# A change to a kernel

A Trainium2 kernel in raw Bass. Each change is traced through the code before it is run; then its result is given, and at the end why.

## The inputs

From the reference program:

~~~python
kernel_name = 'mk_seq_preln_d1_jaxref_r4_826e3a'
_drawn_inputs = setup_inputs
def setup_inputs(seed: int=0):
    np.random.seed(seed)
    _w = jnp.asarray
    def _L0_attn_setup():
        import jax, jax.numpy as jnp
        import numpy as np
        import math
        B, N, E, D = (4, 2048, 256, 64)
        key = jax.random.key(seed)
        kx, kq, kk, kv, ko = jax.random.split(key, 5)
        x = jax.random.normal(kx, (B, N, E), dtype=jnp.float32)
        wq = jnp.sign(jax.random.normal(kq, (D, E), dtype=jnp.float32)) / math.sqrt(E)
        wk = jnp.sign(jax.random.normal(kk, (D, E), dtype=jnp.float32)) / math.sqrt(E)
        wv = jnp.sign(jax.random.normal(kv, (D, E), dtype=jnp.float32)) / math.sqrt(E)
        wo = jnp.sign(jax.random.normal(ko, (E, D), dtype=jnp.float32)) / math.sqrt(D)
        return {'x': x, 'wq': wq, 'wk': wk, 'wv': wv, 'wo': wo}
    _L0_attn_in = _L0_attn_setup()
    def _L0_ffn_setup():
        import jax, jax.numpy as jnp
        import numpy as np
        import math
        BETA = 0.9
        THRESHOLD = 1.0
        NUM_STEPS = 5
        ALPHA = 2.0
        @jax.custom_vjp
        def spike_fn(u):
            return (u > 0).astype(u.dtype)
        def _spike_fwd(u):
            return (spike_fn(u), u)
        def _spike_bwd(u, g):
            s = jnp.pi / 2.0 * ALPHA * u
            return (g * (ALPHA / 2.0) / (1.0 + s * s),)
        spike_fn.defvjp(_spike_fwd, _spike_bwd)
        key = jax.random.key(seed)
        k1, k2, k3 = jax.random.split(key, 3)
        n_embd = 256
        x = jax.random.normal(k1, (4, 512, n_embd), dtype=jnp.float32)
        W_fc = jax.random.normal(k2, (4 * n_embd, n_embd), dtype=jnp.float32) / math.sqrt(n_embd)
        W_proj = jax.random.normal(k3, (n_embd, 4 * n_embd), dtype=jnp.float32) / math.sqrt(4 * n_embd)
        return {'x': x, 'W_fc': W_fc, 'W_proj': W_proj}
    _L0_ffn_in = _L0_ffn_setup()
    _d = {'L0_attn_x': _L0_attn_in['x'], 'L0_attn_wq': _L0_attn_in['wq'], 'L0_attn_wk': _L0_attn_in['wk'], 'L0_attn_wv': _L0_attn_in['wv'], 'L0_attn_wo': _L0_attn_in['wo'], 'L0_ffn_W_fc': _L0_ffn_in['W_fc'], 'L0_ffn_W_proj': _L0_ffn_in['W_proj']}
    _x0 = _d['L0_attn_x']
    _d['L0_attn_x'] = jax.random.normal(jax.random.fold_in(jax.random.key(seed), 1), (8, 1024, 256), dtype=_x0.dtype)
    del _x0
    return _d
def setup_inputs(seed=0):
    import zlib
    import numpy as np
    out = dict(_drawn_inputs(seed))
    spreads = {}
    factors = {}
    for name, (base, spread) in spreads.items():
        noise = np.random.default_rng([zlib.crc32(name.encode()), seed]).standard_normal(out[name].shape)
        drawn = base * np.exp(spread * noise) if base else spread * noise
        out[name] = jnp.asarray(drawn.astype(out[name].dtype))
    for name, factor in factors.items():
        out[name] = (out[name] * factor).astype(out[name].dtype)
    return out
~~~

## The kernel

This version passes the check below. Parts that the changes do not touch are left out, as marked.

~~~python
import concourse.bass as bass
from concourse import mybir
from contextlib import ExitStack
import math
import numpy as np
BATCHES, SEQ, EMB, HEAD, HID = 8, 1024, 256, 64, 1024
P = 128
GROUP = 512
TILES = GROUP // P
GROUPS = BATCHES * SEQ // GROUP
PER_BATCH = SEQ // GROUP
EC = EMB // P
FC = HID // P
GE = TILES * EMB
RING = 4
EPS = 1e-5
ATT_SCALE = math.sqrt(3.0 / HEAD)
BETA, THRESHOLD, NUM_STEPS = 0.9, 1.0, 5
UNROLL = 4
# ... lines 20 to 22 left out
def spike_counts(y):
    y, one = np.float32(y), np.float32(1.0)
    mem, count = np.float32(0.0), 0
    for _ in range(NUM_STEPS):
        reset = one if mem > np.float32(THRESHOLD) else np.float32(0.0)
        mem = np.float32(np.float32(np.float32(BETA) * mem) + y) - reset * np.float32(THRESHOLD)
        count += int(mem > np.float32(THRESHOLD))
    return count
def spike_thresholds():
    found = []
    for n in range(1, NUM_STEPS + 1):
        low, high = (int(np.float32(v).view(np.int32)) for v in (0.01, 4.0))
        while high - low > 1:
            mid = (low + high) // 2
            if spike_counts(np.int32(mid).view(np.float32)) >= n:
                high = mid
            else:
# ... lines 40 to 50 stand in the diff
            return ctx.enter_context(nc.sbuf_tensor(name, shape, dt))
        def bank(name):
            return ctx.enter_context(nc.psum_tensor(name, [P, 512], f32))
        def sem(name):
            return ctx.enter_context(nc.semaphore(name))
        wkv_raw = sb("wkv_raw", [P, EC * 2 * HEAD])
        wqq_raw = sb("wqq_raw", [P, EC * 2 * HEAD])
        wo2 = sb("wo2", [P, EMB])
        wkv_h, wkv_l = (sb(f"wkv_{s}", [P, EC, 2 * HEAD], f32r) for s in "hl")
        wqq_h, wqq_l = (sb(f"wqq_{s}", [P, EC, 2 * HEAD], f32r) for s in "hl")
# ... lines 61 to 74 stand in the diff
        eo_h, eo_l = (sb(f"eo_{s}", [P, EMB], f32r) for s in "hl")
        relu = sb("relu", [P, 2, GROUP])
        hid = sb("hid", [P, 4, GROUP])
        hid_h, hid_l = (sb(f"hid_{s}", [P, 2, FC, GROUP], f32r) for s in "hl")
        wup_raw = hid[:, :, :].rearrange("p s n -> p (s n)")
        wdn_raw = x1[:, 2:4, :].rearrange("p s n -> p (s n)")
        cnt = sb("cnt", [P, 2, 2, EMB])
        credit = sb("credit", [P, 1 + RING + 2])
# ... lines 83 to 97 stand in the diff
            return {0: work_ps[1], 2: y_ps[1]}.get(n, work_ps[0]) if isinstance(r, int) else work_ps[0]
        def kv_bank(r, n):
# ... lines 100 to 109 stand in the diff
        wdn_high, wdn_ready = sem("wdn_high"), sem("wdn_ready")
        stats_done = [sem(f"stats{n}_done") for n in (1, 2)]
# ... lines 112 to 123 stand in the diff
        att_done, x1_ready = sem("att_done"), sem("x1_ready")
        up_done, relu_done, hid_done = sem("up_done"), sem("relu_done"), sem("hid_done")
        hid_high, hid_ready = sem("hid_high"), sem("hid_ready")
        y_done, count_step, out_ready = sem("y_done"), sem("count_step"), sem("out_ready")
        last_y_done, last_step = sem("last_y_done"), sem("last_step")
        y_free = sem("y_free")
        def counted(r, first, per_round):
            assert first > 0 or isinstance(r, int), first
            return r * per_round + first
        def upto(r, n, per=1, plus=0):
            return counted(r, per * n + plus, per * UNROLL)
        def upto_batches(r, n):
# ... lines 136 to 141 stand in the diff
            with eng.Fori(0, LOOPS) as r:
                for j in range(UNROLL):
                    step(r, FIRST + j)
            for i in range(LAST, GROUPS + 1):
                step(0, i)
        def there(r, n):
            return not isinstance(r, int) or 0 <= n < GROUPS
        def is_first(r, i):
            return isinstance(r, int) and i == 0
        def is_last(r, n):
            return isinstance(r, int) and n == GROUPS - 1
        def lane(r, n, which):
            return 1 if isinstance(r, int) and n == 1 else which
# ... lines 155 to 157 left out
        @block.sync
        def _(sp):
            def load(r, n):
# ... lines 161 to 166 stand in the diff
            def store_last(first, end):
                sp.wait_ge(last_step, end * (NUM_STEPS + 1))
                n, cols = GROUPS - 1, slice(first * EMB, end * EMB)
                sp.dma_start(out_d[n, :, cols], x1[:, n % RING, cols]).then_inc(x1_free[n % RING], 16)
# ... lines 171 to 189 stand in the diff
            with sp.Fori(0, loops) as r:
                for j in range(UNROLL):
                    step(r, FIRST + j)
            for i in range(FIRST + UNROLL * loops, GROUPS):
# ... lines 194 to 197 left out
            for n, s in enumerate(x1_free):
                sp.wait_ge(s, 16 * (GROUPS // RING + 1 + 2 * (n == (GROUPS - 1) % RING)))
# ... lines 200 to 205 stand in the diff
                                    pattern=[[-1, P]], channel_multiplier=1).then_inc(ident_ready, 1)
            pool.wait_ge(half_ready, 1)
# ... lines 208 to 220 stand in the diff
                                        ALU.subtract).then_inc(hid_ready, 1)
            def step(r, i):
                for c in range(FC):
                    if c == 1 and there(r, i + 3):
                        inverse_deviation(r, i + 3, 0)
                    if c == 4 and there(r, i + 1):
# ... lines 227 to 233 stand in the diff
            low_half_of_weights(wdn_high, wdn_raw, wdn_h, wdn_l, wdn_ready, 0)
            low_half_of_weights(wdn_high, wdn_raw, wdn_h, wdn_l, wdn_ready, 1)
            inverse_deviation(0, 2, 0)
            inverse_deviation(0, 0, 1)
# ... lines 238 to 245 stand in the diff
                chunks = slice(h * high.shape[1] // 2, (h + 1) * high.shape[1] // 2)
                nc.scalar.activation(high[:, chunks, :], raw.rearrange("p (k n) -> p k n", k=high.shape[1])[:, chunks, :],
                                     ACT.Copy).then_inc(out_high, 1)
            def rectify(r, i, c):
# ... lines 250 to 252 left out
                nc.scalar.activation(relu[:, c % 2, :], hid_ps[c % 2][:, :], ACT.Relu).then_inc(relu_done, 1)
# ... lines 254 to 258 left out
            def high_half(r, i, c):
                act.wait_ge(hid_done, upto(r, i, FC, c + 1))
                nc.scalar.activation(hid_h[:, i % 2, c, :], hid[:, c % 4, :], ACT.Copy).then_inc(hid_high, 1)
            def kvT_out(r, n):
                act.wait_ge(kvT_done, upto(r, n + 1))
                if there(r, n - 1):
# ... lines 265 to 274 stand in the diff
                act.wait_ge(q_done, upto(r, n + 1))
                if there(r, n - 2):
                    act.wait_ge(att_done, upto(r, n - 1))
                nc.scalar.activation(qT[:, n % 2, :], q_bank(r, n)[:, :], ACT.Copy).then_inc(q_high, 1)
            def energy_first_half(r, n):
# ... lines 280 to 282 left out
                nc.scalar.activation(energy_half[:, :], e_ps[:, 0:HEAD], ACT.Copy, scale=ATT_SCALE)\
                    .then_inc(energy_out, 1)
            def eo_high_half(r, n):
                act.wait_ge(eo_done, upto_batches(r, n + 1))
# ... lines 287 to 301 stand in the diff
                    nc.scalar.activation(x2T_h[:, n % 2, k, :], turn2_banks(r, n)[k][:, :], ACT.Copy).then_inc(x2T_high, 1)
            def first_step():
                for c in range(FC):
                    rectify(0, 0, c)
                    if c:
# ... lines 307 to 320 stand in the diff
                high_half(0, 0, FC - 1)
                kv_high_half(0, 3)
            def step(r, i):
                if is_first(r, i):
                    first_step()
                    return
                for c in range(FC):
# ... lines 328 to 334 left out
                    if there(r, i + 2) and closes_batch(i + 2):
                        if c == 1:
                            energy_first_half(r, i + 2)
# ... lines 338 to 344 stand in the diff
                        x2T_high_half(r, i + 1)
                if there(r, i):
# ... lines 347 to 357 stand in the diff
            kvT_out(0, 1)
            kv_high_half(0, 1)
            half_of_columns(w_loaded["up"], wup_raw, wup_h, wup_high, 1)
            energy_first_half(0, PER_BATCH - 1)
            q_high_half(0, 1)
            eo_high_half(0, PER_BATCH - 1)
            half_of_columns(w_loaded["down"], wdn_raw, wdn_h, wdn_high, 0)
            half_of_columns(w_loaded["down"], wdn_raw, wdn_h, wdn_high, 1)
            x2T_high_half(0, 0)
            steps(act, step)
        @block.vector
        def _(dve):
            def as_f32(half):
                return half.bitcast(f32)
            nc.vector.memset(credit[:, 0:1], 0.0).then_inc(y_free, 2)
            for n, s in enumerate(x1_free):
                nc.vector.memset(credit[:, 1 + n:2 + n], 0.0).then_inc(s, 16)
            def low_half_of_weights(out_high, raw, high, low, ready):
# ... lines 376 to 393 stand in the diff
                    last = nc.vector.bn_stats(stat[b][:, t, :], (xs, x1)[which][:, n % RING, t * EMB:(t + 1) * EMB])
                last.then_inc(stats_done[which], 1)
                dve.wait_ge(stats_done[which], upto(r, n + 1))
                nc.vector.memset(credit[:, 1 + RING + which:2 + RING + which], 0.0)
                for t in range(TILES):
                    last = nc.vector.bn_aggr(mv[b][:, t, :], stat[b][:, t, :])
                last.then_inc(aggregated[which], 1)
# ... lines 401 to 435 stand in the diff
                    last = nc.vector.tensor_tensor(x2T_l[:, n % 2, k, :], turn2_banks(r, n)[k][:, :],
                                                   as_f32(x2T_h[:, n % 2, k, :]), ALU.subtract)
                last.then_inc(x2T_ready, 1)
            def q_low_half(r, n):
                dve.wait_ge(q_high, upto(r, n + 1))
                nc.vector.tensor_tensor(qT[HEAD:P, n % 2, :], q_bank(r, n)[HEAD:P, :],
                                        as_f32(qT[HEAD:P, n % 2, :]), ALU.subtract).then_inc(q_ready, 1)
            def energy_sum(r, n):
# ... lines 444 to 446 left out
                for twice in range(2):
                    last = nc.vector.scalar_tensor_tensor(energy[:, twice, :], e_ps[:, HEAD:P], ATT_SCALE,
                                                          energy_half[:, :], ALU.mult, ALU.add)
                last.then_inc(energy_ready, 1)
# ... lines 451 to 456 left out
            def spikes(r, n, pair, ops):
                for o in ops:
# ... lines 459 to 461 left out
                    cols = slice((2 * pair + a) * EMB, (2 * pair + a + 1) * EMB)
# ... lines 463 to 479 left out
            def last_spikes(t):
                cols = slice(t * EMB, (t + 1) * EMB)
# ... lines 482 to 484 left out
                dve.wait_ge(out_ready, 2 * (GROUPS - 1))
                nc.vector.tensor_scalar(acc, y, THETA[0], None, ALU.is_gt).then_inc(last_step, 1)
                for level in range(1, NUM_STEPS):
                    dve.wait_ge(last_step, t * (NUM_STEPS + 1) + level)
                    nc.vector.scalar_tensor_tensor(acc, y, THETA[level], acc, ALU.is_gt, ALU.add)\
                        .then_inc(last_step, 1)
                dve.wait_ge(last_step, t * (NUM_STEPS + 1) + NUM_STEPS)
                nc.vector.scalar_tensor_tensor(mine, acc, 1.0 / NUM_STEPS, mine, ALU.mult, ALU.add)\
                    .then_inc(last_step, 1)
            def first_moments(r, n):
                if isinstance(r, int) and n == 0:
                    dve.wait_ge(first_pair_loaded, 16)
                else:
# ... lines 498 to 514 stand in the diff
                    first_step()
                    return
                if there(r, i + 3):
                    first_moments(r, i + 3)
                if there(r, i + 2):
# ... lines 520 to 534 stand in the diff
                    return
# ... lines 536 to 568 stand in the diff
        def _(pe):
            mm = nc.tensor.matmul
            pe.wait_ge(ident_ready, 1)
            def three(dst, a, b, start, stop):
                mm(dst, a[0], b[0], start=start, stop=False)
                mm(dst, a[0], b[1], start=False, stop=False)
                return mm(dst, a[1], b[0], start=False, stop=stop)
            def keep_warm(rounds, idle=y_ps[1]):
# ... lines 577 to 615 stand in the diff
                for t in range(TILES):
                    cols = slice(t * P, (t + 1) * P)
                    last = nc.tensor.transpose(kv_bank(r, n)[:, cols], kvT[:, cols], ident[:, :])
# ... lines 619 to 631 stand in the diff
                if not closes_batch(n):
                    if there(r, n - PER_BATCH):
                        pe.wait_ge(eo_ready, upto_batches(r, n))
                for t in range(TILES):
                    flat = [kv[:, t, s, :, :].rearrange("p h d -> p (h d)") for s in range(2)]
                    last = mm(e_ps[:, 0:P], flat[1], flat[0], start=(t == 0 and not closes_batch(n)),
                              stop=(t == TILES - 1 and closes_batch(n)))
                last.then_inc(energy_done, 1)
            def energy_times_wo(r, n):
                pe.wait_ge(energy_ready, upto_batches(r, n + 1))
                if isinstance(r, int) and n == PER_BATCH - 1:
                    pe.wait_ge(w_loaded["o"], 16)
                mm(e_ps[:, 0:EMB], energy[:, :, :].rearrange("p t d -> p (t d)"), wo2[:, :],
                   start=True, stop=True).then_inc(eo_done, 1)
            def attend(r, n):
                pe.wait_ge(eo_ready, upto_batches(r, n + PER_BATCH))
                pe.wait_ge(q_ready, upto(r, n + 2 if there(r, n + 1) and not (isinstance(r, int) and n == 1) else n + 1))
                for t in range(TILES):
# ... lines 650 to 652 left out
                    last = mm(dst, q, eo_l[:, :], start=False, stop=True)
                last.then_inc(att_done, 1)
            def project_up(r, i, c):
                if c == 0:
                    pe.wait_ge(x2T_ready, upto(r, i + 1))
# ... lines 658 to 661 left out
                for k in range(EC):
                    cols = slice(c * P, (c + 1) * P)
                    last = three(hid_ps[c % 2][:, :], (wup_h[:, k, cols], wup_l[:, k, cols]),
                                 (x2T_h[:, i % 2, k, :], x2T_l[:, i % 2, k, :]), k == 0, k == EC - 1)
                last.then_inc(up_done, 1)
            def project_down(r, n, c):
# ... lines 668 to 675 left out
                cols = slice(t * P, (t + 1) * P)
                for f in range(half * FC // 2, (half + 1) * FC // 2):
                    last = three(dst, (hid_h[:, n % 2, f, cols], hid_l[:, n % 2, f, cols]),
                                 (wdn_h[:, f, :], wdn_l[:, f, :]), f == 0, f == FC - 1)
                if c % 4 == 3:
                    last.then_inc(y_done, 1)
            def last_project_down(t, halves):
                cols = slice(t * P, (t + 1) * P)
                for half in halves:
                    pe.wait_ge(hid_ready, (GROUPS - 1) * FC + (half + 1) * FC // 2)
                    for f in range(half * FC // 2, (half + 1) * FC // 2):
                        last = three(last_banks[t][:, 0:EMB], (hid_h[:, (GROUPS - 1) % 2, f, cols],
                                                               hid_l[:, (GROUPS - 1) % 2, f, cols]),
                                     (wdn_h[:, f, :], wdn_l[:, f, :]), f == 0, f == FC - 1)
                if 1 in halves:
                    last.then_inc(last_y_done, 1)
# ... lines 692 to 699 stand in the diff
                        project_kv(0, 2)
                    if c == 3:
# ... lines 702 to 708 stand in the diff
                        turn_second(0, 1)
                    if c == 7:
                        turn_kv(0, 3)
            def step(r, i):
                if is_first(r, i):
# ... lines 714 to 723 left out
                for c in range(FC):
# ... lines 725 to 728 left out
                    if c == 0 and there(r, i + 2):
                        project_q(r, i + 2)
                    if c == 1 and there(r, i + 2):
                        energy_sum(r, i + 2)
                    if c == 2 and there(r, i + 2) and closes_batch(i + 2):
# ... lines 734 to 766 stand in the diff
    from concourse.bass_utils import run_bass_kernel_spmd
    def chunks(w):
        rows, n = w.shape
        return np.ascontiguousarray(w.reshape(rows // P, P, n).transpose(1, 0, 2).reshape(P, -1))
    x, wq, wk, wv, wo, w_fc, w_proj = (np.asarray(a) for a in (
# ... lines 772 to 777 stand in the diff
        "w_up": chunks(w_fc.T),
        "w_down": chunks(w_proj.T),
# ... lines 780 to 783 left out
    out = nc.dram_tensor("out_dram", (BATCHES * SEQ, EMB), mybir.dt.float32, kind="ExternalOutput").ap()
    build(nc, *args, out)
    r = run_bass_kernel_spmd(nc, [{f"{n}_dram": a for n, a in arrays.items()}], core_ids=[0])
    return r.results[0]["out_dram"].reshape(BATCHES, SEQ, EMB)
~~~

## The check

Each version is built for the chip and then run in the instruction-level simulator with its race detector on. The run must end, and the outputs must be finite and agree with the reference within bounds. A version can fail by a data race, a semaphore race, a deadlock, NaN or inf, wrong values, a read of memory that it has not written, or a refusal by the build. The simulator fills memory that was never written with NaN and refuses most reads of bytes that still belong to an earlier tile. The race detector takes semaphore waits and drains, with what follows from them, as order. Queue order serves between TensorE's matmuls and transposes, except in the row-tile case below; on another engine it does not order a compute instruction's write after an earlier compute instruction's read, whatever the distance. It also counts as data races, when nothing orders them, two engines on one PSUM bank and 32-partition quadrant, reads included; two matmuls from different row tiles of one tiling mode into one bank and quadrant; and two Pool instructions in which different Q7 cores both read or both write the same 16 partitions, the cores being counted from each operand's start partition. A wait on an engine's compute instruction covers its earlier compute instructions. Most reads of SBUF or PSUM bytes last written under another tensor's name are refused, padding included.

## Change 1, to the kernel above

~~~diff
--- before.py
+++ after.py
@@ -40,11 +40,12 @@
                 low = mid
         found.append(float(np.int32(low).view(np.float32)))
     return found
-def build(nc, x, w_kv, w_qq, w_o, w_up, w_down, out):
+def build(nc, x, x_turned, w_kv, w_qq, w_o, w_up, w_down, out):
     f32, f32r = mybir.dt.float32, mybir.dt.float32r
     ACT, ALU = mybir.ActivationFunctionType, mybir.AluOpType
     THETA = spike_thresholds()
     x_d = x.rearrange("(g p t) e -> g p (t e)", p=P, t=TILES)
+    xT_d = x_turned.rearrange("(g p) n -> g p n", p=P)
     out_d = out.rearrange("(g p t) e -> g p (t e)", p=P, t=TILES)
     with ExitStack() as ctx:
         def sb(name, shape, dt=f32):
@@ -61,14 +62,16 @@
         wup_h, wup_l = (sb(f"wup_{s}", [P, EC, HID], f32r) for s in "hl")
         wdn_h, wdn_l = (sb(f"wdn_{s}", [P, FC, EMB], f32r) for s in "hl")
         ident = sb("ident", [P, P])
+        averager = sb("averager", [P, P])
         xs = sb("xs", [P, RING, GE])
         x1 = sb("x1", [P, RING, GE])
-        xn = sb("xn", [P, GE])
         x2n = sb("x2n", [P, GE])
-        xnT_h, xnT_l = (sb(f"xnT_{s}", [P, 2, EC, GROUP], f32r) for s in "hl")
+        xT_h, xT_l = (sb(f"xT_{s}", [P, 2, EC, GROUP], f32r) for s in "hl")
         x2T_h, x2T_l = (sb(f"x2T_{s}", [P, 2, EC, GROUP], f32r) for s in "hl")
         qT = sb("qT", [P, 2, GROUP], f32r)
         kvT = sb("kvT", [P, GROUP])
+        kv_scaled = sb("kv_scaled", [P, GROUP])
+        xT_raw = sb("xT_raw", [P, EC, GROUP])
         kv = sb("kv", [P, TILES, 2, 2, HEAD], f32r)
         energy_half = sb("energy_half", [P, HEAD])
         energy = sb("energy", [P, 2, HEAD])
@@ -83,15 +86,18 @@
         stat = [sb(f"stat{n}", [P, TILES, 6]) for n in (1, 2)]
         mv = [sb(f"mv{n}", [P, TILES, 2]) for n in (1, 2)]
         ve = [sb(f"ve{n}", [P, TILES]) for n in (1, 2)]
-        rstd = [sb(f"rstd{n}", [P, TILES]) for n in (1, 2)]
+        rstd1 = sb("rstd1", [P, RING, TILES])
+        rstd2 = sb("rstd2", [P, TILES])
         neg_half = sb("neg_half", [P, TILES])
         hid_ps = [bank(f"hid_ps{n}") for n in range(2)]
         y_ps = [bank(f"y_ps{n}") for n in range(2)]
         work_ps = [bank(f"work_ps{n}") for n in range(2)]
         kv_ps = bank("kv_ps")
         e_ps = bank("e_ps")
-        def turn_banks(r, n):
-            return {1: hid_ps, 2: y_ps}.get(n, work_ps) if isinstance(r, int) else work_ps
+        def turned(r, n):
+            if isinstance(r, int) and n == 1:
+                return x2n[:, :].rearrange("p (k n) -> p k n", k=EC)
+            return xT_raw[:, :, :]
         def turn2_banks(r, n):
             return {0: y_ps}.get(n, work_ps) if isinstance(r, int) else work_ps
         def q_bank(r, n):
@@ -100,10 +106,13 @@
             return {1: y_ps[0]}.get(n, kv_ps) if isinstance(r, int) else kv_ps
         last_banks = work_ps + hid_ps
         first_pair_loaded = sem("first_pair_loaded")
+        xT_loaded = [sem(f"xT_loaded{n}") for n in range(2)]
         x_loaded = [sem(f"x_loaded{n}") for n in range(RING)]
         x1_free = [sem(f"x1_free{n}") for n in range(RING)]
         w_loaded = {n: sem(f"w_loaded_{n}") for n in ("kv", "qq", "o", "up", "down")}
         ident_zero, ident_ready, half_ready = sem("ident_zero"), sem("ident_ready"), sem("half_ready")
+        averager_ready, mean_done = sem("averager_ready"), sem("mean_done")
+        wkv_centred, wqq_centred = sem("wkv_centred"), sem("wqq_centred")
         wkv_high, wkv_ready = sem("wkv_high"), sem("wkv_ready")
         wqq_high, wqq_ready = sem("wqq_high"), sem("wqq_ready")
         wup_high, wup_ready = sem("wup_high"), sem("wup_ready")
@@ -112,12 +121,11 @@
         moments_ready = [sem(f"moments{n}_ready") for n in (1, 2)]
         aggregated = [sem(f"moments{n}_aggregated") for n in (1, 2)]
         rstd_ready = [sem(f"rstd{n}_ready") for n in (1, 2)]
-        norm_ready = [sem("xn_ready"), sem("x2n_ready")]
-        norm_turned = [sem("xn_turned"), sem("x2n_turned")]
-        xnT_high, xnT_ready = sem("xnT_high"), sem("xnT_ready")
+        x2n_ready, x2n_turned = sem("x2n_ready"), sem("x2n_turned")
+        xT_high, xT_ready = sem("xT_high"), sem("xT_ready")
         x2T_high, x2T_ready = sem("x2T_high"), sem("x2T_ready")
         kvT_done, kvT_ready = sem("kvT_done"), sem("kvT_ready")
-        kv_turned, kv_high, kv_ready = sem("kv_turned"), sem("kv_high"), sem("kv_ready")
+        kv_turned, kv_in_scale, kv_high, kv_ready = sem("kv_turned"), sem("kv_in_scale"), sem("kv_high"), sem("kv_ready")
         q_done, q_high, q_ready = sem("q_done"), sem("q_high"), sem("q_ready")
         energy_done, energy_out, energy_ready = sem("energy_done"), sem("energy_out"), sem("energy_ready")
         eo_done, eo_high, eo_ready = sem("eo_done"), sem("eo_high"), sem("eo_ready")
@@ -136,6 +144,8 @@
             return counted(r, n // PER_BATCH, UNROLL // PER_BATCH)
         def upto_slot(r, n):
             return counted(r, 16 * (n // RING + 1), 16 * UNROLL // RING)
+        def upto_pair(r, n):
+            return counted(r, 16 * (n // 2 + 1), 16 * UNROLL // 2)
         def steps(eng, step):
             for i in range(0, FIRST):
                 step(0, i)
@@ -161,6 +171,11 @@
                 if there(r, n - RING):
                     sp.wait_ge(x1_ready, upto(r, n - RING + 1))
                 sp.dma_start(xs[:, n % RING, :], x_d[r * UNROLL + n, :, :]).then_inc(x_loaded[n % RING], 16)
+            def load_turned(r, n):
+                if there(r, n - 2):
+                    sp.wait_ge(xT_ready, upto(r, n) if not isinstance(r, int) or n > 2 else 1)
+                sp.dma_start(turned(r, n).rearrange("p k n -> p (k n)"), xT_d[r * UNROLL + n, :, :])\
+                    .then_inc(xT_loaded[n % 2], 16)
             def store(r, n):
                 sp.wait_ge(out_ready, upto(r, n + 1, 2))
                 sp.dma_start(out_d[r * UNROLL + n, :, :], x1[:, n % RING, :]).then_inc(x1_free[n % RING], 16)
@@ -171,19 +186,25 @@
             def step(r, i):
                 if there(r, i + RING + 1):
                     load(r, i + RING + 1)
+                if there(r, i + RING) and not (isinstance(r, int) and i < 0):
+                    load_turned(r, i + RING)
                 if there(r, i - 1):
                     store(r, i - 1)
+            sp.dma_start(wkv_raw[:, :], w_kv).then_inc(w_loaded["kv"], 16)
+            load_turned(0, 0)
+            sp.dma_start(wqq_raw[:, :], w_qq).then_inc(w_loaded["qq"], 16)
             for pair, loaded in enumerate((first_pair_loaded, x_loaded[0])):
                 cols = slice(pair * GE // 2, (pair + 1) * GE // 2)
                 sp.dma_start(xs[:, 0, cols], x_d[0, :, cols]).then_inc(loaded, 16)
+            load_turned(0, 1)
             load(0, 1)
-            sp.dma_start(wkv_raw[:, :], w_kv).then_inc(w_loaded["kv"], 16)
-            sp.dma_start(wqq_raw[:, :], w_qq).then_inc(w_loaded["qq"], 16)
             sp.dma_start(wup_raw, w_up).then_inc(w_loaded["up"], 16)
             sp.dma_start(wdn_raw, w_down).then_inc(w_loaded["down"], 16)
             sp.dma_start(wo2[:, :], w_o).then_inc(w_loaded["o"], 16)
             load(0, 2)
+            load_turned(0, 2)
             load(0, 3)
+            load_turned(0, 3)
             for i in range(-1, FIRST):
                 step(0, i)
             loops = (GROUPS - RING - 1 - FIRST) // UNROLL
@@ -200,6 +221,7 @@
         @block.gpsimd
         def _(pool):
             nc.gpsimd.memset(ident[:, :], 0.0).then_inc(ident_zero, 1)
+            nc.gpsimd.memset(averager[:, :], 1.0 / EMB).then_inc(averager_ready, 1)
             nc.gpsimd.memset(neg_half[:, :], -0.5).then_inc(half_ready, 1)
             pool.wait_ge(ident_zero, 1)
             nc.gpsimd.affine_select(out=ident[:, :], in_=ident[:, :], compare_op=ALU.not_equal, fill=1.0, base=0,
@@ -208,13 +230,20 @@
             def inverse_deviation(r, n, which):
                 pool.wait_ge(moments_ready[which], upto(r, n + 1))
                 b = lane(r, n, which)
-                nc.gpsimd.tensor_tensor(rstd[b][:, :], ve[b][:, :], neg_half[:, :], ALU.pow)\
+                power = rstd2[:, :] if which else rstd1[:, n % RING, :]
+                nc.gpsimd.tensor_tensor(power, ve[b][:, :], neg_half[:, :], ALU.pow)\
                     .then_inc(rstd_ready[which], 1)
             def low_half_of_weights(out_high, raw, high, low, ready, h):
                 pool.wait_ge(out_high, h + 1)
                 chunks = slice(h * high.shape[1] // 2, (h + 1) * high.shape[1] // 2)
                 nc.gpsimd.tensor_tensor(low[:, chunks, :], raw.rearrange("p (k n) -> p k n", k=low.shape[1])[:, chunks, :],
                                         high[:, chunks, :].bitcast(f32), ALU.subtract).then_inc(ready, 1)
+            def xT_low_half(r, n):
+                for k in range(EC):
+                    pool.wait_ge(xT_high, upto(r, n, EC, k + 1))
+                    last = nc.gpsimd.tensor_tensor(xT_l[:, n % 2, k, :], turned(r, n)[:, k, :],
+                                                   xT_h[:, n % 2, k, :].bitcast(f32), ALU.subtract)
+                last.then_inc(xT_ready, 1)
             def low_half(r, i, c):
                 pool.wait_ge(hid_high, upto(r, i, FC, c + 1))
                 nc.gpsimd.tensor_tensor(hid_l[:, i % 2, c, :], hid[:, c % 4, :], hid_h[:, i % 2, c, :].bitcast(f32),
@@ -227,7 +256,9 @@
                         inverse_deviation(r, i + 1, 1)
                     if there(r, i):
                         low_half(r, i, c)
+            xT_low_half(0, 0)
             inverse_deviation(0, 0, 0)
+            xT_low_half(0, 1)
             inverse_deviation(0, 1, 0)
             low_half_of_weights(wup_high, wup_raw, wup_h, wup_l, wup_ready, 0)
             low_half_of_weights(wup_high, wup_raw, wup_h, wup_l, wup_ready, 1)
@@ -238,8 +269,8 @@
             steps(pool, step)
         @block.scalar
         def _(act):
-            def high_half_of_weights(loaded, raw, high, out_high):
-                act.wait_ge(loaded, 16)
+            def high_half_of_weights(centred, raw, high, out_high):
+                act.wait_ge(centred, 1)
                 nc.scalar.activation(high[:, :, :], raw, ACT.Copy).then_inc(out_high, 1)
             def half_of_columns(loaded, raw, high, out_high, h):
                 act.wait_ge(loaded, 16)
@@ -265,10 +296,10 @@
                     act.wait_ge(kv_turned, upto(r, n))
                 nc.scalar.activation(kvT[:, :], kv_bank(r, n)[:, :], ACT.Copy).then_inc(kvT_ready, 1)
             def kv_high_half(r, n):
-                act.wait_ge(kv_turned, upto(r, n + 1))
+                act.wait_ge(kv_in_scale, upto(r, n + 1))
                 if there(r, n - 1):
                     act.wait_ge(energy_done, upto(r, n))
-                src = kv_bank(r, n)[:, :].rearrange("p (a d) -> p a d", d=HEAD)
+                src = kv_scaled[:, :].rearrange("p (a d) -> p a d", d=HEAD)
                 dst = kv[:, :, :, 0, :].rearrange("p t s d -> p (t s) d")
                 nc.scalar.activation(dst, src, ACT.Copy).then_inc(kv_high, 1)
             def q_high_half(r, n):
@@ -287,15 +318,15 @@
                 if there(r, n - 2):
                     act.wait_ge(att_done, upto(r, n - 1))
                 nc.scalar.activation(eo_h[:, :], e_ps[:, 0:EMB], ACT.Copy).then_inc(eo_high, 1)
-            def xnT_high_half(r, n):
-                act.wait_ge(norm_turned[0], upto(r, n + 1))
+            def xT_high_half(r, n):
+                act.wait_ge(xT_loaded[n % 2], upto_pair(r, n))
                 if there(r, n - 2):
                     act.wait_ge(q_done, upto(r, n - 1))
-                    act.wait_ge(kvT_done, upto(r, n - 1))
                 for k in range(EC):
-                    nc.scalar.activation(xnT_h[:, n % 2, k, :], turn_banks(r, n)[k][:, :], ACT.Copy).then_inc(xnT_high, 1)
+                    nc.scalar.activation(xT_h[:, n % 2, k, :], turned(r, n)[:, k, :], ACT.Copy)\
+                        .then_inc(xT_high, 1)
             def x2T_high_half(r, n):
-                act.wait_ge(norm_turned[1], upto(r, n + 1))
+                act.wait_ge(x2n_turned, upto(r, n + 1))
                 if there(r, n - 2):
                     act.wait_ge(up_done, upto(r, n - 1, FC))
                 for k in range(EC):
@@ -307,14 +338,14 @@
                         high_half(0, 0, c - 1)
                     square(0, 0, c)
                     if c == 0:
-                        xnT_high_half(0, 2)
+                        xT_high_half(0, 2)
                     if c == 2:
                         kvT_out(0, 2)
                     if c == 3:
                         q_high_half(0, 2)
                     if c == 4:
                         kv_high_half(0, 2)
-                        xnT_high_half(0, 3)
+                        xT_high_half(0, 3)
                     if c == 6:
                         kvT_out(0, 3)
                         x2T_high_half(0, 1)
@@ -338,7 +369,7 @@
                         if c == 2:
                             eo_high_half(r, i + 2)
                     if c == 4 and there(r, i + 3):
-                        xnT_high_half(r, i + 3)
+                        xT_high_half(r, i + 3)
                     if c == 6 and there(r, i + 3):
                         kvT_out(r, i + 3)
                     if c == 6 and there(r, i + 1):
@@ -347,11 +378,11 @@
                     high_half(r, i, FC - 1)
                 if there(r, i + 3):
                     kv_high_half(r, i + 3)
-            high_half_of_weights(w_loaded["kv"], wkv_raw[:, :], wkv_h, wkv_high)
-            high_half_of_weights(w_loaded["qq"], wqq_raw[:, :], wqq_h, wqq_high)
-            xnT_high_half(0, 0)
+            xT_high_half(0, 0)
+            high_half_of_weights(wkv_centred, wkv_raw[:, :], wkv_h, wkv_high)
+            high_half_of_weights(wqq_centred, wqq_raw[:, :], wqq_h, wqq_high)
+            xT_high_half(0, 1)
             kvT_out(0, 0)
-            xnT_high_half(0, 1)
             kv_high_half(0, 0)
             half_of_columns(w_loaded["up"], wup_raw, wup_h, wup_high, 0)
             q_high_half(0, 0)
@@ -376,18 +407,33 @@
                 dve.wait_ge(out_high, 1)
                 nc.vector.tensor_tensor(low[:, :, :], raw.rearrange("p (k n) -> p k n", k=low.shape[1]),
                                         as_f32(high[:, :, :]), ALU.subtract).then_inc(ready, 1)
+            def centre_weights(loaded, raw, first, centred):
+                dve.wait_ge(loaded, 16)
+                dve.wait_ge(mean_done, first + 1)
+                w = raw.rearrange("p (k n) -> p k n", k=EC)
+                mean = hid_ps[first][:, 0:2 * HEAD].unsqueeze(1).broadcast_to([P, EC, 2 * HEAD])
+                nc.vector.tensor_tensor(w, w, mean, ALU.subtract).then_inc(centred, 1)
+            def kv_scale(r, n):
+                dve.wait_ge(kv_turned, upto(r, n + 1))
+                dve.wait_ge(rstd_ready[0], upto(r, n + 1))
+                by_token = rstd1[:, n % RING, :].unsqueeze(2).broadcast_to([P, TILES, 2 * HEAD])
+                nc.vector.tensor_tensor(kv_scaled[:, :].rearrange("p (t d) -> p t d", t=TILES),
+                                        kv_bank(r, n)[:, :].rearrange("p (t d) -> p t d", t=TILES),
+                                        by_token, ALU.mult).then_inc(kv_in_scale, 1)
             def kv_low_half(r, n):
                 dve.wait_ge(kv_high, upto(r, n + 1))
-                src = kv_bank(r, n)[:, :].rearrange("p (a d) -> p a d", d=HEAD)
+                src = kv_scaled[:, :].rearrange("p (a d) -> p a d", d=HEAD)
                 high = kv[:, :, :, 0, :].rearrange("p t s d -> p (t s) d")
                 low = kv[:, :, :, 1, :].rearrange("p t s d -> p (t s) d")
                 nc.vector.tensor_tensor(low, src, as_f32(high), ALU.subtract).then_inc(kv_ready, 1)
             def moments(r, n, which):
                 b = lane(r, n, which)
                 if there(r, n - 1) and b == which:
-                    dve.wait_ge(norm_ready[which], upto(r, n, 2))
+                    dve.wait_ge(rstd_ready[which], upto(r, n))
+                    if which:
+                        dve.wait_ge(x2n_ready, upto(r, n, 2))
                 if isinstance(r, int) and which == 1 and n == 0:
-                    dve.wait_ge(norm_ready[0], 4)
+                    dve.wait_ge(rstd_ready[0], 2)
                 for t in range(TILES):
                     if t == TILES // 2 and isinstance(r, int) and n == 0 and which == 0:
                         dve.wait_ge(x_loaded[0], 16)
@@ -401,35 +447,34 @@
                 dve.wait_ge(aggregated[which], upto(r, n + 1))
                 nc.vector.tensor_scalar(ve[b][:, :], mv[b][:, :, 1], EPS, None, ALU.add)\
                     .then_inc(moments_ready[which], 1)
-            def normalise(r, n, which):
-                b = lane(r, n, which)
-                dve.wait_ge(rstd_ready[which], upto(r, n + 1))
-                if there(r, n - 1) and b == which:
-                    dve.wait_ge(norm_turned[which], upto(r, n))
-                if isinstance(r, int) and which == 1 and n == 0:
-                    dve.wait_ge(norm_turned[0], 2)
+            def normalise(r, n):
+                dve.wait_ge(rstd_ready[1], upto(r, n + 1))
+                if there(r, n - 1):
+                    dve.wait_ge(x2n_turned, upto(r, n))
+                else:
+                    dve.wait_ge(xT_ready, 2)
                 for t in range(TILES):
                     cols = slice(t * EMB, (t + 1) * EMB)
-                    last = nc.vector.tensor_scalar((xn, x2n)[b][:, cols], (xs, x1)[which][:, n % RING, cols],
-                                                   mv[b][:, t, 0:1], rstd[b][:, t:t + 1],
-                                                   ALU.subtract, ALU.mult)
+                    last = nc.vector.tensor_scalar(x2n[:, cols], x1[:, n % RING, cols], mv[1][:, t, 0:1],
+                                                   rstd2[:, t:t + 1], ALU.subtract, ALU.mult)
                     if t % 2:
-                        last.then_inc(norm_ready[which], 1)
+                        last.then_inc(x2n_ready, 1)
             def residual(r, n):
                 dve.wait_ge(att_done, upto(r, n + 1))
                 dve.wait_ge(x1_free[n % RING], upto_slot(r, n))
-                for k in range(2):
-                    cols = slice(k * 512, (k + 1) * 512)
-                    last = nc.vector.tensor_tensor(x1[:, n % RING, cols], work_ps[k][:, :], xs[:, n % RING, cols],
-                                                   ALU.add)
+                for t in range(TILES):
+                    cols = slice(t * EMB, (t + 1) * EMB)
+                    att = work_ps[t // 2][:, (t % 2) * EMB:(t % 2 + 1) * EMB]
+                    last = nc.vector.scalar_tensor_tensor(x1[:, n % RING, cols], att, rstd1[:, n % RING, t:t + 1],
+                                                          xs[:, n % RING, cols], ALU.mult, ALU.add)
                 last.then_inc(x1_ready, 1)
                 dve.wait_ge(x1_ready, upto(r, n + 1))
-            def xnT_low_half(r, n):
+            def xT_low_half(r, n):
                 for k in range(EC):
-                    dve.wait_ge(xnT_high, upto(r, n, EC, k + 1))
-                    last = nc.vector.tensor_tensor(xnT_l[:, n % 2, k, :], turn_banks(r, n)[k][:, :],
-                                                   as_f32(xnT_h[:, n % 2, k, :]), ALU.subtract)
-                last.then_inc(xnT_ready, 1)
+                    dve.wait_ge(xT_high, upto(r, n, EC, k + 1))
+                    last = nc.vector.tensor_tensor(xT_l[:, n % 2, k, :], turned(r, n)[:, k, :],
+                                                   as_f32(xT_h[:, n % 2, k, :]), ALU.subtract)
+                last.then_inc(xT_ready, 1)
             def x2T_low_half(r, n):
                 for k in range(EC):
                     dve.wait_ge(x2T_high, upto(r, n, EC, k + 1))
@@ -498,17 +543,18 @@
                     dve.wait_ge(x_loaded[n % RING], upto_slot(r, n))
                 moments(r, n, 0)
             def first_step():
-                normalise(0, 2, 0)
-                xnT_low_half(0, 2)
-                first_moments(0, 3)
+                xT_low_half(0, 2)
                 residual(0, 1)
                 moments(0, 1, 1)
+                first_moments(0, 2)
+                normalise(0, 1)
+                q_low_half(0, 2)
+                kv_scale(0, 2)
                 kv_low_half(0, 2)
-                normalise(0, 3, 0)
-                q_low_half(0, 2)
-                normalise(0, 1, 1)
-                xnT_low_half(0, 3)
                 x2T_low_half(0, 1)
+                xT_low_half(0, 3)
+                first_moments(0, 3)
+                kv_scale(0, 3)
                 kv_low_half(0, 3)
             def step(r, i):
                 if is_first(r, i):
@@ -520,15 +566,13 @@
                     q_low_half(r, i + 2)
                 if there(r, i + 2) and closes_batch(i + 2):
                     energy_sum(r, i + 2)
-                if there(r, i + 3):
-                    normalise(r, i + 3, 0)
                 if there(r, i + 2) and closes_batch(i + 2):
                     eo_low_half(r, i + 2)
                 if there(r, i + 1):
                     residual(r, i + 1)
                     moments(r, i + 1, 1)
                 if there(r, i + 3):
-                    xnT_low_half(r, i + 3)
+                    xT_low_half(r, i + 3)
                 if is_last(r, i - 1):
                     for t in range(TILES):
                         last_spikes(t)
@@ -536,33 +580,33 @@
                 if there(r, i - 1):
                     spikes(r, i - 1, 0, range(0, PAIR_OPS // 2))
                 if there(r, i + 1):
-                    normalise(r, i + 1, 1)
+                    normalise(r, i + 1)
                 if there(r, i - 1):
                     spikes(r, i - 1, 0, range(PAIR_OPS // 2, PAIR_OPS))
                 if there(r, i + 1):
                     x2T_low_half(r, i + 1)
                 if there(r, i + 3):
+                    kv_scale(r, i + 3)
                     kv_low_half(r, i + 3)
                 if there(r, i - 1):
                     spikes(r, i - 1, 1, range(PAIR_OPS))
+            centre_weights(w_loaded["kv"], wkv_raw[:, :], 0, wkv_centred)
             first_moments(0, 0)
-            normalise(0, 0, 0)
+            low_half_of_weights(wkv_high, wkv_raw[:, :], wkv_h, wkv_l, wkv_ready)
+            centre_weights(w_loaded["qq"], wqq_raw[:, :], 1, wqq_centred)
             first_moments(0, 1)
-            low_half_of_weights(wkv_high, wkv_raw[:, :], wkv_h, wkv_l, wkv_ready)
-            xnT_low_half(0, 0)
-            normalise(0, 1, 0)
+            kv_scale(0, 0)
             low_half_of_weights(wqq_high, wqq_raw[:, :], wqq_h, wqq_l, wqq_ready)
-            xnT_low_half(0, 1)
             kv_low_half(0, 0)
             q_low_half(0, 0)
+            kv_scale(0, 1)
             kv_low_half(0, 1)
             energy_sum(0, PER_BATCH - 1)
             q_low_half(0, 1)
             eo_low_half(0, PER_BATCH - 1)
-            first_moments(0, 2)
             residual(0, 0)
             moments(0, 0, 1)
-            normalise(0, 0, 1)
+            normalise(0, 0)
             x2T_low_half(0, 0)
             steps(dve, step)
         @block.tensor
@@ -577,39 +621,30 @@
                 with pe.Fori(0, rounds) as _:
                     for _ in range(UNROLL):
                         nc.tensor.transpose(idle[:, 0:P], ident[:, :], ident[:, :])
-            def turn_first(r, n):
-                if isinstance(r, int) and n == 2:
-                    pe.wait_ge(x2T_ready, 1)
-                if n >= 3 or not isinstance(r, int):
-                    pe.wait_ge(x1_ready, upto(r, n - 1))
+            def average_weights(loaded, raw, first):
+                pe.wait_ge(loaded, 16)
+                for k in range(EC):
+                    last = mm(hid_ps[first][:, 0:2 * HEAD], averager[:, :], raw[:, k * 2 * HEAD:(k + 1) * 2 * HEAD],
+                              start=(k == 0), stop=(k == EC - 1))
+                last.then_inc(mean_done, 1)
+            def turn_second(r, n):
                 for t in range(TILES):
                     if t % 2 == 0:
-                        pe.wait_ge(norm_ready[0], upto(r, n, 2, t // 2 + 1))
-                    for k in range(EC):
-                        at = t * EMB + k * P
-                        last = nc.tensor.transpose(turn_banks(r, n)[k][:, t * P:(t + 1) * P],
-                                                   (xn, x2n)[lane(r, n, 0)][:, at:at + P], ident[:, :])
-                last.then_inc(norm_turned[0], 1)
-            def turn_second(r, n):
-                if there(r, n + 2) and turn2_banks(r, n) is work_ps:
-                    pe.wait_ge(xnT_ready, upto(r, n + 3))
-                for t in range(TILES):
-                    if t % 2 == 0:
-                        pe.wait_ge(norm_ready[1], upto(r, n, 2, t // 2 + 1))
+                        pe.wait_ge(x2n_ready, upto(r, n, 2, t // 2 + 1))
                     for k in range(EC):
                         at = t * EMB + k * P
                         last = nc.tensor.transpose(turn2_banks(r, n)[k][:, t * P:(t + 1) * P], x2n[:, at:at + P],
                                                    ident[:, :])
-                last.then_inc(norm_turned[1], 1)
+                last.then_inc(x2n_turned, 1)
             def project_kv(r, n):
-                pe.wait_ge(xnT_ready, upto(r, n + 1))
+                pe.wait_ge(xT_ready, upto(r, n + 1))
                 if there(r, n - 2):
                     pe.wait_ge(kv_ready, upto(r, n))
                 if isinstance(r, int) and n == 0:
                     pe.wait_ge(wkv_ready, 1)
                 for k in range(EC):
                     last = three(kv_bank(r, n)[:, :], (wkv_h[:, k, :], wkv_l[:, k, :]),
-                                 (xnT_h[:, n % 2, k, :], xnT_l[:, n % 2, k, :]), k == 0, k == EC - 1)
+                                 (xT_h[:, n % 2, k, :], xT_l[:, n % 2, k, :]), k == 0, k == EC - 1)
                 last.then_inc(kvT_done, 1)
             def turn_kv(r, n):
                 pe.wait_ge(kvT_ready, upto(r, n + 1))
@@ -619,13 +654,13 @@
                 last.then_inc(kv_turned, 1)
             def project_q(r, n):
                 if isinstance(r, int) and n < 3:
-                    pe.wait_ge(xnT_ready, n + 1)
+                    pe.wait_ge(xT_ready, n + 1)
                     pe.wait_ge(wqq_ready, 1)
                 else:
                     pe.wait_ge(x2T_ready, upto(r, n - 1))
                 for k in range(EC):
                     last = three(q_bank(r, n)[:, :], (wqq_h[:, k, :], wqq_l[:, k, :]),
-                                 (xnT_h[:, n % 2, k, :], xnT_l[:, n % 2, k, :]), k == 0, k == EC - 1)
+                                 (xT_h[:, n % 2, k, :], xT_l[:, n % 2, k, :]), k == 0, k == EC - 1)
                 last.then_inc(q_done, 1)
             def energy_sum(r, n):
                 pe.wait_ge(kv_ready, upto(r, n + 1))
@@ -692,8 +727,6 @@
             def first_step():
                 for c in range(FC):
                     project_up(0, 0, c)
-                    if c == 0:
-                        turn_first(0, 2)
                     if c == 1:
                         attend(0, 1)
                     if c == 2:
@@ -702,7 +735,6 @@
                         project_q(0, 2)
                     if c == 4:
                         turn_kv(0, 2)
-                        turn_first(0, 3)
                     if c == 6:
                         energy_sum(0, 2)
                         project_kv(0, 3)
@@ -734,33 +766,32 @@
                         energy_times_wo(r, i + 2)
                     if c == 3 and there(r, i + 1):
                         attend(r, i + 1)
-                    if c == 4 and there(r, i + 3):
-                        turn_first(r, i + 3)
                     if c == 6 and there(r, i + 3):
                         project_kv(r, i + 3)
                     if c == 6 and there(r, i + 1):
                         turn_second(r, i + 1)
                     if c == 7 and there(r, i + 3):
                         turn_kv(r, i + 3)
-            keep_warm(9)
-            turn_first(0, 0)
-            keep_warm(2)
+            keep_warm(4)
+            pe.wait_ge(averager_ready, 1)
+            average_weights(w_loaded["kv"], wkv_raw, 0)
+            average_weights(w_loaded["qq"], wqq_raw, 1)
+            keep_warm(4)
             project_kv(0, 0)
-            turn_first(0, 1)
+            project_q(0, 0)
             turn_kv(0, 0)
-            project_q(0, 0)
             project_kv(0, 1)
+            project_q(0, 1)
+            turn_kv(0, 1)
             energy_sum(0, 0)
-            turn_kv(0, 1)
-            project_q(0, 1)
             energy_sum(0, 1)
-            keep_warm(2)
+            keep_warm(4)
             energy_times_wo(0, PER_BATCH - 1)
             keep_warm(2)
             attend(0, 0)
-            keep_warm(8)
+            keep_warm(16)
             turn_second(0, 0)
-            keep_warm(2, work_ps[1])
+            keep_warm(4, work_ps[1])
             steps(pe, step)
 def kernel(L0_attn_x, L0_attn_wq, L0_attn_wk, L0_attn_wv, L0_attn_wo, L0_ffn_W_fc, L0_ffn_W_proj):
     import concourse.bacc as bacc
@@ -772,6 +803,7 @@
         L0_attn_x, L0_attn_wq, L0_attn_wk, L0_attn_wv, L0_attn_wo, L0_ffn_W_fc, L0_ffn_W_proj))
     arrays = {
         "x": np.ascontiguousarray(x.reshape(-1, EMB)),
+        "x_turned": np.ascontiguousarray(x.reshape(GROUPS, P, TILES, EC, P).transpose(0, 4, 3, 2, 1).reshape(GROUPS * P, -1)),
         "w_kv": chunks(np.concatenate([wk.T, wv.T], axis=1)),
         "w_qq": chunks(np.concatenate([wq.T, wq.T], axis=1)),
         "w_o": np.concatenate([wo.T, wo.T], axis=0),
~~~

### Trace

1. The hunks in order.
 - Arguments: `x_turned` and `xT_d` are added.
 - Buffers: `averager`, `kv_scaled`, `xT_raw`, `xT_h/l`, `rstd1[P,RING,TILES]` and `rstd2` come in; `xn` goes. `turned` gives x2n for n=1, else xT_raw.
 - Semaphores: `xT_loaded[2]`, `averager_ready`, `mean_done`, `wkv_centred`, `wqq_centred`, `kv_in_scale`, `xT_high`, `xT_ready`, `x2n_ready` and `x2n_turned`, with the helper `upto_pair`.
 - SP: `load_turned`, and a new load order.
 - Pool: the averager memset, rstd slots, and `xT_low_half` for groups 0 and 1.
 - ACT: weight halves from centred raws; kv high half from `kv_scaled`; `xT_high_half`.
 - DVE: `centre_weights`, `kv_scale`, `residual` scaled by rstd1, `normalise` for x1 only, and a new prologue and first step.
 - PE: `average_weights` into hid_ps; the first turning is removed; the prologue is reordered.
 - Host: array `x_turned`.

2. Space. Large buffers in bytes: xs and x1 32768, x2n 4096, xT 16384, x2T 16384, qT 4096, kvT 2048, kv_scaled 2048, xT_raw 4096, kv 4096, the two small raws 2048, wo2 1024, kv/qq halves 4096, up/down halves 32768, ident and averager 1024, eo 2048, relu 4096, hid 8192, hid halves 65536, energies 768, cnt 4096. That is 211712. Credit and statistics add 412, giving 212124. The Trainium skill's SBUF page leaves about 208 KiB, 212992 bytes, after the DMA scratch. The sum fits narrowly.

3. Operands. `average_weights` multiplies fp32 SBUF operands into `hid_ps[first][:, 0:128]`, 512 bytes of a bank. Two chunks of weight 1/256 over 128 rows give the mean over 256. `centre_weights` has one PSUM input, as does `kv_scale`. The residual's pointer scalar is [P,1] in SBUF. Pool touches no PSUM. Nothing is refused.

4. Values. Centring W over EMB gives W·(x−mean), and rstd is applied later per token: to kv in `kv_scale`, to the attention output in `residual`. Host order (g, e within chunk, chunk, t, p) matches the `turned` view [P, EC, 512] with column t·128+p. The algebra holds.

5. Does `load_turned` overwrite a live buffer? n=2 waits `xT_ready` 1, so group 0 has left xT_raw. n=3 waits 3, and n=4 waits 4. In the loop, n waits for n, the low half of n−1. Group 1 lies in x2n; `normalise(0, 0)` waits `xT_ready` 2 before writing it. Semaphore values for `xT_loaded[0]` are 16, 32, 48 for groups 0, 2, 4, and the earlier DMA on that parity has always landed. Closed. The same wait puts Pool's increments 1 and 2 before DVE's third.

6. Are the rstd1 slots safe? Pool writes slot n%4 after `moments_ready[0]` n+1, issued in DVE step n−3, after `residual(n-4)` of step n−5. `ve[0]` is guarded by `rstd_ready[0]` n. Lane 1 serves group 1, then second moments 0 wait `rstd_ready[0]` 2. Closed.

7. New buffer `kv_scaled`: one slot. The writer is `kv_scale` on DVE; the readers are `kv_high_half` on ACT and `kv_low_half` on DVE. Does a wait put write n after low-half read n−1? The writer waits `kv_turned` n+1 and `rstd_ready[0]` n+1. For n≥2, `project_kv(n)` has `if there(r, n - 2): pe.wait_ge(kv_ready, upto(r, n))`. That covers the low half of n−1, and `turn_kv(n)` follows through `kvT_ready`. A middle group n=6 waits `kv_ready` 6, and the last, 15, waits 15. These close.

8. The case n=1. `there(0, -1)` is false, so `project_kv(0, 1)` waits only `xT_ready` 2, which Pool supplies. The DVE prologue runs `kv_low_half(0, 0)`, `q_low_half(0, 0)`, `kv_scale(0, 1)`. The first reads `kv_scaled` and increments `kv_ready` to 1. `q_low_half` waits `q_high` 1. `kv_scale(0, 1)` waits `kv_turned` 2 and `rstd_ready[0]` 2.
 - `rstd_ready[0]` 2 comes from Pool after `first_moments(0, 1)`, which lies before the read.
 - `q_high` 1 comes from `q_done` 1; `project_q(0, 0)` waits `xT_ready` 1 and `wqq_ready` 1, the latter from a DVE instruction before the read.
 - `kv_turned` 2 comes from PE's `turn_kv(0, 1)`, which waits `kvT_ready` 2. That is ACT's `kvT_out(0, 1)`, behind `kvT_done` 2 and `kv_turned` 1.
 - PE's first wait on `kv_ready` 1 is `energy_sum(0, 0)`, now after `turn_kv(0, 1)`.

 No chain includes completion of `kv_low_half(0, 0)`. ACT's read is covered, because `kvT_out(0, 1)` comes later on ACT than `kv_high_half(0, 0)`. The DVE read is not covered. Under the check, DVE queue order does not put a write after an earlier read, so all 512 columns of `kv_scaled` are in a data race.

9. Remaining prologue. DVE no longer runs `first_moments(0, 2)` there; it is in `first_step`, after `residual(0, 1)` and `moments(0, 1, 1)`. Pool's printed prologue still has `inverse_deviation(0, 2, 0)` before `inverse_deviation(0, 0, 1)`. The former waits `moments_ready[0]` 3, while DVE has supplied 2. DVE's `normalise(0, 0)` waits `rstd_ready[1]` 1, which only Pool's latter call gives. DVE cannot reach `first_step`, and Pool cannot pass. This is a circular wait, certain on every schedule.

10. Which comes first? `kv_scale(0, 1)` stands well before `normalise(0, 0)` on DVE, and all its producers (ACT, PE to `turn_kv(0, 1)`, Pool to `inverse_deviation(0, 1, 0)`) precede the stall. The unordered write is therefore executed before the engines stop. Both faults are certain. A detector that checks accesses as they run meets the race first; one that reports only after a finished run would leave the deadlock as the visible failure. The forecast is the data race on `kv_scaled`, with the deadlock as the close alternative.

Verdict before the run: it fails with a data race (chance of passing: 2 in 100).

### Result

The version deadlocked.

~~~text
DeadlockException: Deadlock detected!
simulate(): machine quiescent with 52 timeline(s) still parked — deadlock:
  core 0 I-1300: parked on SemWait { wait: SyncWait { sync_type: semaphore, id: 147, ant_name: Some("kv_turned"), wait_mode: sem_ge_imm, wait_value: Some(1), wait_reg: None }, receive_overhead_ns: 11 }
  core 0 I-228: parked on SemWait { wait: SyncWait { sync_type: semaphore, id: 127, ant_name: Some("wup_high"), wait_mode: sem_ge_imm, wait_value: Some(1), wait_reg: None }, receive_overhead_ns: 35 }
  core 0 I-2375: parked on SemWait { wait: SyncWait { sync_type: semaphore, id: 126, ant_name: Some("wqq_ready"), wait_mode: sem_ge_imm, wait_value: Some(1), wait_reg: None }, receive_overhead_ns: 29 }
[cut]
~~~

## Trying a fix

The cut message shows waits on `wqq_ready` 1, `kv_turned` 1 and `wup_high` 1. PE's `project_q(0, 0)` waits for `wqq_ready`. DVE gives it only after `kv_scale(0, 0)`, which waits for `kv_turned` 1 from `turn_kv(0, 0)`, behind that same projection. ACT therefore stops at `kv_high_half(0, 0)`, and Pool lacks `wup_high`. The new prologue order sets this off, so the low half must precede `kv_scale(0, 0)`.

Late moments close two more loops: `inverse_deviation(0, 2, 0)`, and `inverse_deviation(0, 3, 0)` against `normalise(0, 1)`. In a fourth, `project_kv(0, 3)` needs `xT_low_half(0, 3)`, behind `x2T_low_half(0, 1)`, whose high half follows `kvT_out(0, 3)`. Moving these DVE calls earlier suits the other queues. Step 8's overwrite of `kv_scaled` needs a wait on `kv_ready`.

~~~diff
--- before.py
+++ after.py
@@ -415,4 +415,6 @@
                 nc.vector.tensor_tensor(w, w, mean, ALU.subtract).then_inc(centred, 1)
             def kv_scale(r, n):
+                if there(r, n - 1):
+                    dve.wait_ge(kv_ready, upto(r, n))
                 dve.wait_ge(kv_turned, upto(r, n + 1))
                 dve.wait_ge(rstd_ready[0], upto(r, n + 1))
@@ -545,14 +547,13 @@
             def first_step():
                 xT_low_half(0, 2)
+                first_moments(0, 3)
                 residual(0, 1)
                 moments(0, 1, 1)
-                first_moments(0, 2)
                 normalise(0, 1)
                 q_low_half(0, 2)
                 kv_scale(0, 2)
                 kv_low_half(0, 2)
+                xT_low_half(0, 3)
                 x2T_low_half(0, 1)
-                xT_low_half(0, 3)
-                first_moments(0, 3)
                 kv_scale(0, 3)
                 kv_low_half(0, 3)
@@ -596,6 +597,6 @@
             centre_weights(w_loaded["qq"], wqq_raw[:, :], 1, wqq_centred)
             first_moments(0, 1)
+            low_half_of_weights(wqq_high, wqq_raw[:, :], wqq_h, wqq_l, wqq_ready)
             kv_scale(0, 0)
-            low_half_of_weights(wqq_high, wqq_raw[:, :], wqq_h, wqq_l, wqq_ready)
             kv_low_half(0, 0)
             q_low_half(0, 0)
@@ -605,4 +606,5 @@
             q_low_half(0, 1)
             eo_low_half(0, PER_BATCH - 1)
+            first_moments(0, 2)
             residual(0, 0)
             moments(0, 0, 1)
~~~

The query weights now need nothing from `turn_kv(0, 0)`, and the moments of groups 2 and 3 come before Pool's blocking calls. `xT_low_half(0, 3)` needs only ACT's work at chunk 4, before `kvT_out(0, 3)`. The wait for `kv_ready` n orders both reads of `kv_scaled` before write n. It adds no cycle, since DVE issued that low half earlier. Left-out waits in `square` or `project_down` could hide another fault, but the printed order supports a pass. Chance of passing: 82 in 100.

The patched version passed the check.

The pass bears out the four moves and the wait as one patch; no run tested a hunk alone, and the patched version was not run on a chip. It cures the deadlock. From group 2 on, the wait for `kv_ready` repeats an order that step 7 found. Given up is the later place of two `first_moments` calls, of `xT_low_half(0, 3)` and of the low half of the query weights. The forecast's doubt about left-out waits was a guess.

## Why change 1 failed

A queue's later increment cannot meet an earlier wait that depends on it. The rule follows from in-order queues in the code. Before the change, `turn_kv(0, 0)` stood ahead of `project_q(0, 0)` on PE, and DVE made the query low half ahead of `kv_low_half(0, 0)`. A chip would hang too (not run); the Trainium skill's page on debugging hangs names unsatisfiable semaphore waits as a cause.

The trace in hindsight. Step 8 missed the cycle. It says rightly that `wqq_ready` 1 comes "from a DVE instruction before the read", but it did not ask whether DVE reaches that instruction, which follows `kv_scale(0, 0)` and so needs `kv_turned` 1. Its conclusion that the columns of `kv_scaled` are in a data race is false of this run, in which neither that read nor that write is executed. Listing the DVE prologue beside PE's `project_q(0, 0)`, `turn_kv(0, 0)` would have shown the cycle.

Step 10 is therefore false: `kv_scale(0, 1)` never runs, so the race cannot be met first. The missing order itself is real in the code, and the patched version adds `dve.wait_ge(kv_ready, upto(r, n))`; no run reported that race.

Step 9 found a genuine later cycle on `inverse_deviation(0, 2, 0)`, but execution never reaches it; the patched version moves `first_moments(0, 2)` back into the DVE prologue. Step 9 also stopped short of two more in the first step, those of `first_moments(0, 3)` and `xT_low_half(0, 3)`. None of the later cycles appears in the failing run.

To carry over. When a change reorders calls or adds a wait on any engine, write the queues involved side by side and check that no awaited increment stands behind a wait that depends on the waiting queue going on, from the first call on.
